# A change to a kernel

A Trainium2 kernel in raw Bass. Each change is traced through the code before it is run; then its result is given, and at the end why.

## The reference

~~~python
import numpy as np
import jax
import jax.numpy as jnp
def _softmax(x, axis=-1):
    return jax.nn.softmax(x, axis=axis)
def _gelu(x):
    return jax.nn.gelu(x, approximate=True)
def _silu(x):
    return jax.nn.silu(x)
def _sigmoid(x):
    return jax.nn.sigmoid(x)
def _layernorm(x, axis=-1, eps=1e-5):
    m = jnp.mean(x, axis=axis, keepdims=True)
    v = jnp.var(x, axis=axis, keepdims=True)
    return (x - m) / jnp.sqrt(v + eps)
def _scatter_add(tgt, idx, src, axis=0):
    return tgt.at[idx].add(src)
def _segment_sum(src, seg, n):
    return jax.ops.segment_sum(src, seg, n)
kernel_name = 'mk_adj_preln_d1_adj_128_10e8f1'
def setup_inputs(seed: int = 0):
    np.random.seed(seed)
    _w = jnp.asarray
    def _rec_inputs():
        import jax
        import jax.numpy as jnp
        _gk = jax.random.key(seed)
        x = -0.000929 + 1 * jax.random.normal(jax.random.fold_in(_gk, 1), (8192, 128), jnp.float32)
        _a = jax.random.bernoulli(jax.random.fold_in(_gk, 2), 0.000488281, (8192, 8192))
        adj = _a.astype(jnp.int32)
        return x, adj
    x, adj = _rec_inputs()
    def _L0_gnn_setup():
        import jax, jax.numpy as jnp
        import numpy as np
        NEG_INF = -9000000000000000.0
        ALPHA = 0.2
        key = jax.random.key(seed)
        k1, k2, k3, k4 = jax.random.split(key, 4)
        N, F_in, F_out = (8192, 128, 128)
        x = jax.random.normal(k1, (N, F_in), dtype=jnp.float32)
        adj = jax.random.randint(k2, (N, N), 0, 2, dtype=jnp.int32)
        W = jax.random.normal(k3, (F_in, F_out), dtype=jnp.float32) * (1.0 / np.sqrt(F_in))
        a = jax.random.normal(k4, (2 * F_out, 1), dtype=jnp.float32) * (1.0 / np.sqrt(2 * F_out))
        return {'x': x, 'adj': adj, 'W': W, 'a': a}
    _L0_gnn_all = _L0_gnn_setup()
    _L0_gnn_in = {k: v for k, v in _L0_gnn_all.items() if k in ('W', 'a', )}
    del _L0_gnn_all
    return {
        "x": x,
        "adj": adj,
        "L0_gnn_W": _L0_gnn_in["W"],
        "L0_gnn_a": _L0_gnn_in["a"],
    }
def reference(x, adj, L0_gnn_W, L0_gnn_a):
    import jax
    import jax.numpy as jnp
    def _L0_gnn_ref(x, adj, W, a):
        import jax, jax.numpy as jnp
        import numpy as np
        NEG_INF = -9000000000000000.0
        ALPHA = 0.2
        h = x @ W
        F_out = h.shape[1]
        a_src = a[:F_out, 0]
        a_dst = a[F_out:, 0]
        s_src = h @ a_src
        s_dst = h @ a_dst
        e = jax.nn.leaky_relu(s_src[:, None] + s_dst[None, :], negative_slope=ALPHA)
        e = jnp.where(adj > 0, e, jnp.float32(NEG_INF))
        attention = jax.nn.softmax(e, axis=1)
        h_prime = attention @ h
        return h_prime
    h = jnp.maximum(_layernorm(x, axis=-1), 0.0)
    x = x + _L0_gnn_ref(h, adj, L0_gnn_W, L0_gnn_a)
    return x
_drawn_inputs = setup_inputs
def setup_inputs(seed=0):
    import zlib
    import numpy as np
    out = dict(_drawn_inputs(seed))
    spreads = {}
    factors = {}
    for name, (base, spread) in spreads.items():
        noise = np.random.default_rng([zlib.crc32(name.encode()), seed]).standard_normal(out[name].shape)
        drawn = base * np.exp(spread * noise) if base else spread * noise
        out[name] = jnp.asarray(drawn.astype(out[name].dtype))
    for name, factor in factors.items():
        out[name] = (out[name] * factor).astype(out[name].dtype)
    return out
~~~

## The kernel

This version passes the check below. Parts that the changes do not touch are left out, as marked.

~~~python
import concourse.bass as bass
from concourse import mybir
from contextlib import ExitStack
P = 128
N = 8192
F = 128
TILES = N // P
QUARTER = TILES // 4
FOUR = 4
FOURS = TILES // FOUR
BATCH = 2
BATCHES = TILES // BATCH
# ... lines 13 to 28 stand in the diff
S_COL, D_COL = F, F + 1
REC = WIDE + 4
REC_S, REC_NODE, REC_ONE = WIDE, WIDE + 1, WIDE + 2
EPS = 1e-5
# ... lines 33 to 40 stand in the diff
        self.sem, self.base, self.n, self.total = sem, credit, 0, credit
    def add(self, ins):
        ins.then_inc(self.sem, 1)
        self.n += 1
        return self.value()
# ... lines 46 to 54 left out
def gat_kernel(nc, x, adj, W, a, out):
    f32, bf16 = mybir.dt.float32, mybir.dt.bfloat16
    i32, u32 = mybir.dt.int32, mybir.dt.uint32
    ALU, ACT, AX = mybir.AluOpType, mybir.ActivationFunctionType, mybir.AxisListType
    table = nc.dram_tensor("table", (N, ROW), f32).ap()
    ctx = ExitStack()
    with ctx:
        def sb(name, shape, dt):
            return ctx.enter_context(nc.sbuf_tensor(name, shape, dt))
# ... lines 64 to 86 stand in the diff
        node0 = sb("node0", [P, BATCH], i32)
        ident = sb("ident", [P, P], f32)
# ... lines 89 to 102 stand in the diff
        fence = sb("fence", [P, 1], f32)
        pool_fence = sb("pool_fence", [P, 1], f32)
        rest = sb("rest", [P, BIT_COLS], f32)
        words = sb("words", [P, BATCH, WIDE], f32)
        wi = [sb(f"wi{k}", [P, BATCH, WIDE], i32) for k in range(3)]
# ... lines 108 to 119 left out
        wide_base = sb("wide_base", [P, 1], f32)
        pos = sb("pos", [P, BATCH], f32)
        one_hot = sb("one_hot", [P, BATCH, P], f32)
        unfit = sb("unfit", [P, 4, BATCH], f32)
        unfit_top = sb("unfit_top", [P, 1], f32)
# ... lines 125 to 131 stand in the diff
        weight = sb("weight", [P, BATCH, SLOTS], f32)
        m4 = sb("m4", [P, BATCH], f32)
        l4 = sb("l4", [P, BATCH], f32)
        alone = sb("alone", [P, BATCH], f32)
        w_rec = sb("w_rec", [P, REC], f32)
        w_gathered = sb("w_gathered", [P, WIDE, ROW], f32)
        w_index = sb("w_index", [P, WIDE + 1], u32)
        w_valid = sb("w_valid", [P, WIDE], f32)
        w_tmp = sb("w_tmp", [P, 3, WIDE], f32)
# ... lines 141 to 167 stand in the diff
        records_closed, records_read = sem("records_closed"), sem("records_read")
        w_index_ready, w_gathers, w_logits, w_exp, w_out_ready, w_stored = (
            sem("w_index_ready"), sem("w_gathers"), sem("w_logits"), sem("w_exp"), sem("w_out_ready"), sem("w_stored"))
        unfit_ready, unfit_summed, verdict = sem("unfit_ready"), sem("unfit_summed"), sem("verdict")
        dn_diag, dn_bcast, dn_adj, dn_x, dn_h, dn_out = (
            sem("dn_diag"), sem("dn_bcast"), sem("dn_adj"), sem("dn_x"), sem("dn_h"), sem("dn_out"))
        dn_row, dn_step, dn_sum, pool_step = sem("dn_row"), sem("dn_step"), sem("dn_sum"), sem("pool_step")
        keys_made, a_loaded = sem("keys_made"), sem("a_loaded")
        dn_max, dn_exp, dn_blk, dn_tr, dn_pt, dn_mm, dn_o = (
            sem("dn_max"), sem("dn_exp"), sem("dn_blk"), sem("dn_tr"), sem("dn_pt"), sem("dn_mm"), sem("dn_o"))
        block = ctx.enter_context(nc.Block())
        @block.sync
        def _(sp):
            for k in range(4):
# ... lines 182 to 204 stand in the diff
            with sp.If(unfit_nodes > 0):
                sp.nop().then_inc(dn_out, 16)
                with sp.Fori(0, TILES) as t:
                    sp.wait_ge(dn_o, t + 1)
                    sp.dma_start(dense_adj, adj[bass.ts(t, P), :]).then_inc(dn_adj, 16)
                    sp.dma_start(x_row, x[bass.ts(t, P), :]).then_inc(dn_x, 16)
                    with sp.Fori(0, TILES // 4) as j:
                        sp.wait_ge(dn_mm, t * (TILES // 4) + j + 1)
                        sp.dma_start(h_blk, table[bass.ts(j, 4 * P), 0:F].rearrange("(b p) f -> p b f", p=P)).then_inc(dn_h, 16)
                    sp.wait_ge(dn_o, t + 2)
                    sp.dma_start(out[bass.ts(t, P), :], o_row).then_inc(dn_out, 16)
                sp.wait_ge(dn_out, 16 * (TILES + 1))
        @block.gpsimd
        def _(pool):
            nc.gpsimd.iota(diff, [[1, P]], base=0, channel_multiplier=-1).then_inc(iotas, 1)
            nc.gpsimd.iota(column, [[1, P]], base=1, channel_multiplier=0).then_inc(iotas, 1)
            nc.gpsimd.iota(node0[:], [[P, BATCH]], base=0, channel_multiplier=1).then_inc(iotas, 1)
            nc.gpsimd.iota(key_parts[:, 0, :], [[0, 2], [1, 256]], base=0, channel_multiplier=0).then_inc(iotas, 1)
# ... lines 223 to 237 stand in the diff
                    if not first:
                        pool.wait_ge(out_ready, i - BUFS + 1)
                    pool.wait_ge(index_ready, i + 1)
                    pool.wait_ge(pool_step, i + 1)
                    nc.gpsimd.tensor_tensor(pool_fence[:], pool_fence[:], pool_fence[:], ALU.add).then_inc(pool_step, 1)
                    for b in range(BATCH):
                        for k in range(SLOTS):
                            nc.gpsimd.indirect_dma_start(
                                g_view[buf][:, b, k, :], None, table,
                                bass.IndirectOffsetOnAxis(index[:, buf, b, k:k + 1], 0),
                                bounds_check=N - 1, oob_is_err=False).then_inc(gathers_done[buf], 16)
            def wide_gather(g):
                pool.wait_ge(w_index_ready, g + 1)
                for k in range(WIDE):
                    nc.gpsimd.indirect_dma_start(
                        w_gathered[:, k, :], None, table, bass.IndirectOffsetOnAxis(w_index[:, k:k + 1], 0),
                        bounds_check=N - 1, oob_is_err=False).then_inc(w_gathers, 16)
                nc.gpsimd.indirect_dma_start(
# ... lines 256 to 263 stand in the diff
                    bounds_check=N - 1, oob_is_err=False).then_inc(w_stored, 16)
            gather_batches(0, first=True)
# ... lines 266 to 275 stand in the diff
        def _(act):
            act.dma_start(w_ext[:, 0:F], W).then_inc(w_loaded, 16)
            for k in (0, 1):
                act.dma_start(a_sb[:, k:k + 1], a[k * F:(k + 1) * F, :]).then_inc(a_loaded, 16)
            act.wait_ge(w_transposed, 1)
# ... lines 281 to 339 stand in the diff
            with act.If(unfit_nodes > 0):
                act.nop().then_inc(dn_pt, 1)
                with act.Fori(0, TILES) as t:
                    act.wait_ge(dn_max, t + 1)
                    nc.scalar.activation(dense_e, dense_e, ACT.Exp, bias=cols[:, 0:1], accum_out=cols[:, 1:2]
                                         ).then_inc(dn_exp, 1)
                    act.wait_ge(dn_exp, t + 1)
                    with act.Fori(0, TILES // 4) as j:
                        act.wait_ge(dn_tr, t * (TILES // 4) + j + 1)
# ... lines 349 to 354 left out
        def _(dve):
            done = Count(dve_step)
            def settled():
                dve.wait_ge(dve_step, done.value())
            def fenced():
                settled()
                done.add(nc.vector.memset(fence[:], 0.0))
            v = nc.vector
            done.add(v.memset(ones[:], 1.0))
            done.add(v.memset(ones_b[:], 1.0))
            done.add(v.memset(zeros[:], 0.0))
# ... lines 366 to 372 stand in the diff
            done.add(v.tensor_copy(column_1[:], column))
            settled()
            v.memset(rec[:], 1.0).then_inc(const_made, 1)
            def statistics(k):
                first_tile = k * QUARTER
                dve.wait_ge(x_loaded[k], 16)
                for half in (0, 1):
                    settled()
                    for b in range(QUARTER // 2):
                        done.add(v.bn_stats(stats[:, b], x_all[:, first_tile + half * (QUARTER // 2) + b, :]))
                    settled()
                    for b in range(QUARTER // 2):
# ... lines 385 to 461 stand in the diff
                done.add(v.tensor_scalar(wi[0][:], words[:], float(BIT_COLS), None, ALU.mult))
                settled()
                done.add(v.tensor_scalar(wi[1][:], wi[0][:], BIT_COLS - 1, None, ALU.bitwise_and))
                done.add(v.tensor_scalar(wi[2][:], wi[0][:], 9, None, ALU.arith_shift_right))
# ... lines 466 to 509 left out
            def place_wide(i):
# ... lines 511 to 515 left out
                for b in range(BATCH):
                    ins = v.tensor_scalar(one_hot[:, b], column_1[:], pos[:, b:b + 1], None, ALU.is_equal)
# ... lines 518 to 539 left out
            def weighted_sum(i, par, gathered_times):
# ... lines 541 to 545 left out
                done.add(v.tensor_scalar(alone[:], l4[:], 0.5, None, ALU.is_lt))
                done.add(v.tensor_scalar(m4[:], l4[:], 0.5, None, ALU.max))
                settled()
# ... lines 549 to 581 stand in the diff
                fenced()
                remove_words(1)
                dve.wait_ge(words_read, i * BATCH + 2)
                fenced()
                second_words(1)
                settled()
                decode(i, buf)
                if lagging:
                    weighted_sum(i - LAG, (buf - LAG) % BUFS, q + (buf >= LAG))
                place_wide(i)
            def main_round(q, first=False):
                for buf in range(BUFS):
                    step(q, buf, not (first and buf < LAG))
            def wide_index(g):
                dve.wait_ge(records_closed, g + 1)
                if g:
                    dve.wait_ge(w_stored, 16 * g)
# ... lines 599 to 605 stand in the diff
                settled()
                done.add(v.scalar_tensor_tensor(w_index[:, 0:WIDE], w_rec[:, 0:WIDE], -float(EXP_BIAS), w_tmp[:, 0],
# ... lines 608 to 611 left out
            def wide_sum(g):
# ... lines 613 to 629 left out
                for k in range(WIDE):
                    settled()
                    ins = v.scalar_tensor_tensor(w_x[:], w_gathered[:, k, 0:F], w_tmp[:, 2, k:k + 1], w_x[:], ALU.mult, ALU.add)
                    if k < WIDE - 1:
                        done.add(ins)
                ins.then_inc(w_out_ready, 1)
            def main_rounds(lo, hi):
                with dve.Fori(lo, hi) as q:
                    done.enter(q - lo, BUFS * DVE_STEPS)
                    main_round(q)
                    done.leave(hi - lo)
# ... lines 641 to 646 stand in the diff
            wide_index(1)
            for i in range(BATCHES - LAG, BATCHES):
                logits(i, i % BUFS, ROUNDS)
                weighted_sum(i, i % BUFS, ROUNDS)
            wide_sum(1)
            settled()
            v.tensor_scalar(unfit_top[:], unfit_all[:], 0.0, None, ALU.is_gt).then_inc(unfit_ready, 1)
            dve.wait_ge(unfit_summed, 1)
            v.tensor_copy(unfit_n[:], banks[:, 4, 0:1]).then_inc(verdict, 1)
# ... lines 656 to 696 left out
        def _(pe):
            mm = nc.tensor.matmul
            pe.wait_ge(const_made, 1)
            pe.wait_ge(w_loaded, 16)
            nc.tensor.transpose(banks[:, 6, 0:P], w_ext[:, 0:F], ident[:]).then_inc(w_transposed, 1)
            pe.wait_ge(w_copied, 1)
            pe.wait_ge(a_loaded, 32)
# ... lines 704 to 710 stand in the diff
                    ins = nc.tensor.transpose(banks[:, par, b * P:(b + 1) * P], normed[par][:, b], ident[:])
                ins.then_inc(transposed, 1)
            def project(g, par):
                pe.wait_ge(relu_ready, g + 1)
                if not starts(g):
                    pe.wait_ge(rows_ready, g - 1)
                for b in range(FOUR):
                    at = b % 2 * ROW
                    ins = mm(banks[:, 2 + 2 * par + b // 2, at:at + ROW], relu_t[par][:, b], w_ext[:], start=True, stop=True)
# ... lines 720 to 727 left out
            project_pair(0)
# ... lines 729 to 747 stand in the diff
                pe.wait_ge(wide_flagged, i + 1)
                if not starts_int(i):
                    pe.wait_ge(one_hot_ready, i)
                for b in range(BATCH):
                    mm(banks[:, 2, b:b + 1], before[:], is_wide[:, b:b + 1], start=True, stop=(b == 0))
                    for c in range(b):
                        mm(banks[:, 2, b:b + 1], ones_b[:], is_wide[:, c:c + 1], start=False, stop=(c == b - 1))
                for b in range(BATCH):
                    ins = mm(banks[:, 2, BATCH:BATCH + 1], ones_b[:], is_wide[:, b:b + 1], start=(b == 0), stop=(b == BATCH - 1))
                ins.then_inc(prefix_ready, 1)
            def add_records(i):
                pe.wait_ge(one_hot_ready, i + 1)
# ... lines 760 to 786 stand in the diff
            pe.wait_ge(verdict, 1)
            unfit_nodes = pe.value_load(unfit_n[0:1, 0:1], min_val=0, max_val=N)
            with pe.If(unfit_nodes > 0):
# ... lines 790 to 797 left out
                with pe.Fori(0, TILES) as t:
                    pe.wait_ge(dn_o, t + 1)
                    mm(banks[:, 5, 0:F], ones[:], d_diag, start=True, stop=False)
                    with pe.Fori(0, TILES // 4) as j:
                        at = t * (TILES // 4) + j
                        pe.wait_ge(dn_blk, at + 1)
                        pe.wait_ge(dn_pt, at + 1)
                        for b in range(4):
                            ins = nc.tensor.transpose(banks[:, 4, b * P:(b + 1) * P], e_blk[:, b], ident[:])
# ... lines 807 to 809 left out
                        for b in range(4):
                            ins = mm(banks[:, 5, 0:F], p_t[:, b], h_blk[:, b], start=False, stop=False)
                        ins.then_inc(dn_mm, 1)
                    mm(banks[:, 5, 0:F], ones[:], d_diag, start=False, stop=True).then_inc(dn_sum, 1)
def starts(g):
    return isinstance(g, int) and g < 2
def starts_int(i):
    return isinstance(i, int) and i == 0
# ... lines 818 to 830 left out
~~~

## The check

Each version is built for the chip and then run in the instruction-level simulator with its race detector on. The run must end, and the outputs must be finite and agree with the reference within bounds. A version can fail by a data race, a semaphore race, a deadlock, NaN or inf, wrong values, a read of memory that it has not written, or a refusal by the build. The simulator fills memory that was never written with NaN and refuses most reads of bytes that still belong to an earlier tile. The race detector takes semaphore waits and drains, with what follows from them, as order. Queue order serves between TensorE's matmuls and transposes, except in the row-tile case below; on another engine it does not order a compute instruction's write after an earlier compute instruction's read, whatever the distance. It also counts as data races, when nothing orders them, two engines on one PSUM bank and 32-partition quadrant, reads included; two matmuls from different row tiles of one tiling mode into one bank and quadrant; and two Pool instructions in which different Q7 cores both read or both write the same 16 partitions, the cores being counted from each operand's start partition. A wait on an engine's compute instruction covers its earlier compute instructions. Most reads of SBUF or PSUM bytes last written under another tensor's name are refused, padding included.

## Change 1, to the kernel above

~~~diff
--- before.py
+++ after.py
@@ -13,16 +13,16 @@
 BUFS = 4
 LAG = 2
 ROUNDS = BATCHES // BUFS
-UNITS = 8
-UNIT_STEPS = UNITS // (BATCH * 2)
 GROUPS = 2
 GROUP_ROUNDS = ROUNDS // GROUPS
+GROUP_BATCHES = BATCHES // GROUPS
 BIT_COLS = 512
 BITS = N // BIT_COLS
 HALVES = 2
+UNITS = BATCH * HALVES
 HALF = N // HALVES
 HALF_BITS = BITS // HALVES
-AHEAD = 5
+STORE_LAG = 6
 SLOTS = 8
 WIDE = 16
 ROW = F + 2
@@ -33,8 +33,8 @@
 ALPHA = 0.2
 MASKED = 9e15
 EXP_BIAS = 127 * BIT_COLS
-DVE_STEPS = 72
-ROW_BUFS = 8
+DVE_STEPS = 73
+MAGIC = 0x5F3759DF
 SKIP = 100000.0
 class Count:
     def __init__(self, sem, credit=0):
@@ -64,23 +64,20 @@
         def sem(name):
             return ctx.enter_context(nc.semaphore(name))
         adj_buf = sb("adj_buf", [P, UNITS, HALF], i32)
+        mask_buf = sb("mask_buf", [P, UNITS, HALF], bf16)
         gathered = sb("gathered", [P, BUFS, BATCH * SLOTS * ROW], f32)
-        mask_buf = sb("mask_buf", [P, HALVES, HALF], bf16)
-        x_all = gathered[:, :, :].rearrange("p a n -> p (a n)")[:, 0:N].rearrange("p (t f) -> p t f", f=F)
         g_view = [gathered[:, buf, :].rearrange("p (b k n) -> p b k n", b=BATCH, k=SLOTS) for buf in range(BUFS)]
-        work = mask_buf[:, :, :].rearrange("p h n -> p (h n)").bitcast(f32)
-        normed = [work[:, 512 * k:512 * k + 512].rearrange("p (b f) -> p b f", b=FOUR) for k in (0, 1)]
-        relu_t = [work[:, 1024 + 512 * k:1536 + 512 * k].rearrange("p (b f) -> p b f", b=FOUR) for k in (0, 1)]
-        spare = adj_buf[:, UNITS - 2:, :].rearrange("p u n -> p (u n)").bitcast(f32)
-        rows = [spare[:, k * FOUR * ROW:(k + 1) * FOUR * ROW].rearrange("p (b n) -> p b n", b=FOUR) for k in range(ROW_BUFS)]
+        rows_all = gathered[:, :, :].rearrange("p a (t n) -> p (a t) n", n=ROW)
+        x_all = sb("x_all", [P, TILES, F], f32)
+        work = sb("work", [P, 4, FOUR, F], f32)
+        normed, relu_t = [work[:, 0], work[:, 1]], [work[:, 2], work[:, 3]]
         e_blk, p_t = normed[0], relu_t[0]
-        h_blk = work[:, 2048:2560].rearrange("p (b f) -> p b f", b=FOUR)
+        h_blk = x_all[:, 0:FOUR, :]
         x_row, o_row, d_diag = normed[1][:, 0, :], normed[1][:, 1, :], normed[1][:, 2, :]
-        flat = adj_buf[:, :, :].rearrange("p u n -> p (u n)")
-        dense_adj = flat[:, 0:N]
-        dense_d = flat[:, N:2 * N].bitcast(f32)
-        dense_e = flat[:, 2 * N:3 * N].bitcast(f32)
-        dense_m = flat[:, 3 * N:4 * N].bitcast(f32)
+        dense_adj = adj_buf[:, 0:2, :].rearrange("p u n -> p (u n)")
+        dense_d = adj_buf[:, 2:4, :].rearrange("p u n -> p (u n)").bitcast(f32)
+        dense_e = mask_buf[:, :, :].rearrange("p u n -> p (u n)").bitcast(f32)
+        dense_m = gathered[:, :, :].rearrange("p a n -> p (a n)")[:, 0:N]
         w_ext = sb("w_ext", [P, ROW], f32)
         a_sb = sb("a_sb", [P, 2], f32)
         column_1 = sb("column_1", [P, P], f32)
@@ -89,14 +86,17 @@
         ones = sb("ones", [P, P], f32)
         ones_b = sb("ones_b", [P, P], bf16)
         before = sb("before", [P, P], bf16)
-        bit_ident = sb("bit_ident", [P, HALF_BITS, P], bf16)
+        bit_ident = sb("bit_ident", [P, BITS, P], bf16)
+        minus_half = sb("minus_half", [P, 1], f32)
         key_rows = sb("key_rows", [P, BIT_COLS], bf16)
         stats = sb("stats", [P, QUARTER // 2, 6], f32)
         mv_all = sb("mv_all", [P, TILES, 2], f32)
-        std = sb("std", [P, TILES], f32)
         rstd = sb("rstd", [P, TILES], f32)
-        newton = sb("newton", [P, QUARTER], f32)
-        eps = sb("eps", [P, 1], f32)
+        nbias = sb("nbias", [P, TILES], f32)
+        newton = sb("newton", [P, 2, QUARTER], f32)
+        r_sums = sb("r_sums", [P, FOURS], f32)
+        r_sum = sb("r_sum", [P, 1], f32)
+        r_sum_cols = sb("r_sum_cols", [P, P], f32)
         var_e = sb("var_e", [P, TILES], f32)
         mean_h = sb("mean_h", [P, F], f32)
         sd_all = sb("sd_all", [P, TILES, 2], f32)
@@ -125,7 +125,6 @@
         zeros = sb("zeros", [P, REC], f32)
         unfit_all = sb("unfit_all", [P, 1], f32)
         unfit_n = sb("unfit_n", [P, 1], i32)
-        x_out = sb("x_out", [P, BUFS, BATCH, F], f32)
         e = sb("e", [P, BATCH, SLOTS], f32)
         e2 = sb("e2", [P, BATCH, SLOTS], f32)
         prob = sb("prob", [P, BATCH, SLOTS], f32)
@@ -141,27 +140,26 @@
         w_x = sb("w_x", [P, F], f32)
         w_m = sb("w_m", [P, 2], f32)
         cols = sb("cols", [P, 4], f32)
-        w_t = x_out[:, 0, 0]
-        diff, column = x_out[:, 1, 0].bitcast(i32), x_out[:, 1, 1].bitcast(i32)
-        row_sum = x_out[:, 2:4].rearrange("p a b f -> p (a b) f")
         w_flat = w_gathered[:, :, :].rearrange("p k n -> p (k n)")
         key_parts = w_flat[:, 0:2 * BIT_COLS].bitcast(i32).rearrange("p (a n) -> p a n", a=2)
         key_tmp = w_flat[:, 2 * BIT_COLS:3 * BIT_COLS]
+        diff, column, w_t = [w_flat[:, 3 * BIT_COLS + k * P:3 * BIT_COLS + (k + 1) * P] for k in range(3)]
+        diff, column = diff.bitcast(i32), column.bitcast(i32)
         banks = ctx.enter_context(nc.psum_tensor("banks", [P, 8, 512], f32))
         dve_step = sem("dve_step")
         x_loaded = [sem(f"x_loaded{k}") for k in range(4)]
         w_loaded, iotas, const_made = sem("w_loaded"), sem("iotas"), sem("const_made")
         w_transposed, w_copied, wa_made, w_ready = sem("w_transposed"), sem("w_copied"), sem("wa_made"), sem("w_ready")
-        var_made, std_made, normed_ready, transposed = sem("var_made"), sem("std_made"), sem("normed_ready"), sem("transposed")
-        relu_ready, projected, rows_ready, summed = sem("relu_ready"), sem("projected"), sem("rows_ready"), sem("summed")
-        rows_stored = [sem(f"rows_stored{k}") for k in range(ROW_BUFS)]
-        mean_summed, mean_ready = sem("mean_summed"), sem("mean_ready")
+        rstd_ready, normed_act, normed_pool, transposed = (
+            sem("rstd_ready"), sem("normed_act"), sem("normed_pool"), sem("transposed"))
+        relu_ready, projected, rows_ready, sd_ready = sem("relu_ready"), sem("projected"), sem("rows_ready"), sem("sd_ready")
+        rows_stored = [sem(f"rows_stored{k}") for k in range(4)]
+        r_summed, mean_ready = sem("r_summed"), sem("mean_ready")
         adj_loaded = [sem(f"adj_loaded{u}") for u in range(UNITS)]
         mask_ready, half_packed, words_read = sem("mask_ready"), sem("half_packed"), sem("words_read")
         index_ready = sem("index_ready")
         gathers_done = [sem(f"gathers_done{k}") for k in range(BUFS)]
-        x_tile = [sem(f"x_tile{k}") for k in range(BUFS)]
-        out_stored = [sem(f"out_stored{k}") for k in range(BUFS)]
+        out_stored = [sem(f"out_stored{g}") for g in range(GROUPS)]
         logits_ready, exp_ready, out_ready = sem("logits_ready"), sem("exp_ready"), sem("out_ready")
         wide_flagged, prefix_ready, one_hot_ready, records_added = (
             sem("wide_flagged"), sem("prefix_ready"), sem("one_hot_ready"), sem("records_added"))
@@ -182,23 +180,35 @@
                 sp.dma_start(x_all[:, k * QUARTER:(k + 1) * QUARTER, :],
                              x[k * QUARTER * P:(k + 1) * QUARTER * P, :].rearrange("(t p) f -> p t f", p=P)
                              ).then_inc(x_loaded[k], 16)
-            def load_unit(n, u):
-                sp.dma_start(adj_buf[:, u, :], adj[bass.ds((n * (UNITS // HALVES) + u // HALVES) * P, P),
+            def load_unit(i, u):
+                sp.dma_start(adj_buf[:, u, :], adj[bass.ds((i * BATCH + u // HALVES) * P, P),
                                                    u % HALVES * HALF:(u % HALVES + 1) * HALF]).then_inc(adj_loaded[u], 16)
+            def load_batch(i):
+                for u in range(UNITS):
+                    sp.wait_ge(mask_ready, (i - 1) * UNITS + u + 1)
+                    load_unit(i, u)
+            def store_batch(i, group):
+                sp.wait_ge(out_ready, i + 1)
+                sp.dma_start(out[bass.ds(i * (BATCH * P), BATCH * P), :].rearrange("(b p) f -> p b f", p=P),
+                             x_all[:, bass.ds(i * BATCH, BATCH), :]).then_inc(out_stored[group], 16)
             for u in range(UNITS):
-                if u >= 2:
-                    sp.wait_ge(adj_loaded[u - 2], 16)
-                if u == UNITS - 2:
-                    for k in range(ROW_BUFS):
-                        sp.wait_ge(rows_stored[k], 16 * (FOURS // ROW_BUFS))
-                    sp.wait_ge(summed, FOURS + 1)
                 load_unit(0, u)
-            with sp.Fori(1, N * N // (UNITS * P * HALF)) as n:
-                for u in range(UNITS):
-                    sp.wait_ge(mask_ready, n * UNITS + u + 1 - AHEAD)
-                    load_unit(n, u)
-            for buf in range(BUFS):
-                sp.wait_ge(out_stored[buf], 16 * ROUNDS)
+            for k in range(4):
+                sp.wait_ge(rows_ready, (k + 1) * (FOURS // 4))
+                sp.dma_start(table[k * QUARTER * P:(k + 1) * QUARTER * P, :].rearrange("(t p) n -> p t n", p=P),
+                             rows_all[:, k * QUARTER:(k + 1) * QUARTER, :]).then_inc(rows_stored[k], 16)
+            with sp.Fori(1, STORE_LAG) as i:
+                load_batch(i)
+            with sp.Fori(STORE_LAG, GROUP_BATCHES + STORE_LAG) as i:
+                load_batch(i)
+                store_batch(i - STORE_LAG, 0)
+            with sp.Fori(GROUP_BATCHES + STORE_LAG, BATCHES) as i:
+                load_batch(i)
+                store_batch(i - STORE_LAG, 1)
+            for i in range(BATCHES - STORE_LAG, BATCHES):
+                store_batch(i, 1)
+            for g in range(GROUPS):
+                sp.wait_ge(out_stored[g], 16 * GROUP_BATCHES)
             sp.wait_ge(w_stored, 16 * GROUPS)
             sp.wait_ge(verdict, 1)
             unfit_nodes = sp.value_load(unfit_n[0:1, 0:1], min_val=0, max_val=N)
@@ -223,15 +233,22 @@
             nc.gpsimd.iota(key_parts[:, 1, :], [[1, 2], [0, 256]], base=0, channel_multiplier=0).then_inc(iotas, 1)
             nc.gpsimd.memset(w_x[:], 0.0).then_inc(iotas, 1)
             nc.gpsimd.memset(pool_fence[:], 0.0).then_inc(pool_step, 1)
-            nc.gpsimd.memset(row_sum, 0.0).then_inc(summed, 1)
-            with pool.Fori(0, FOURS // ROW_BUFS) as q:
-                for k in range(ROW_BUFS):
-                    pool.wait_ge(rows_ready, ROW_BUFS * q + k + 1)
-                    pool.wait_ge(summed, ROW_BUFS * q + k + 1)
-                    nc.gpsimd.tensor_tensor(row_sum, row_sum, rows[k][:, :, 0:F], ALU.add).then_inc(summed, 1)
-            for k in range(ROW_BUFS):
-                pool.wait_ge(rows_stored[k], 16 * (FOURS // ROW_BUFS))
-            pool.wait_ge(normed_ready, FOURS)
+            def normalize(g, par):
+                pool.wait_ge(rstd_ready, (g * FOUR) // QUARTER + 1)
+                if g >= 2:
+                    pool.wait_ge(transposed, g - 1)
+                for b in (2, 3):
+                    t = g * FOUR + b
+                    ins = nc.gpsimd.tensor_scalar(normed[par][:, b], x_all[:, t, :], mv_all[:, t, 0:1], rstd[:, t:t + 1],
+                                                  ALU.subtract, ALU.mult)
+                ins.then_inc(normed_pool, 1)
+            for g in range(FOURS):
+                normalize(g, g % 2)
+            pool.wait_ge(rows_ready, FOURS)
+            nc.gpsimd.tensor_copy(sd_all[:], rows_all[:, :, S_COL:ROW]).then_inc(sd_ready, 1)
+            for k in range(4):
+                pool.wait_ge(rows_stored[k], 16)
+            pool.wait_ge(sd_ready, 1)
             def gather_batches(q, first=False):
                 for buf in range(BUFS):
                     i = BUFS * q + buf
@@ -256,8 +273,7 @@
                     w_x[:], None, x, bass.IndirectOffsetOnAxis(w_index[:, WIDE:WIDE + 1], 0),
                     bounds_check=N - 1, oob_is_err=False).then_inc(w_gathers, 16)
             def wide_store(g):
-                for buf in range(BUFS):
-                    pool.wait_ge(out_stored[buf], 16 * GROUP_ROUNDS * (g + 1))
+                pool.wait_ge(out_stored[g], 16 * GROUP_BATCHES)
                 pool.wait_ge(w_out_ready, g + 1)
                 nc.gpsimd.indirect_dma_start(
                     out, bass.IndirectOffsetOnAxis(w_index[:, WIDE:WIDE + 1], 0), w_x[:], None,
@@ -266,10 +282,10 @@
             with pool.Fori(1, GROUP_ROUNDS) as q:
                 gather_batches(q)
             wide_gather(0)
-            gather_batches(GROUP_ROUNDS)
+            with pool.Fori(GROUP_ROUNDS, ROUNDS - 1) as q:
+                gather_batches(q)
             wide_store(0)
-            with pool.Fori(GROUP_ROUNDS + 1, ROUNDS) as q:
-                gather_batches(q)
+            gather_batches(ROUNDS - 1)
             wide_gather(1)
             wide_store(1)
         @block.scalar
@@ -281,59 +297,60 @@
             nc.scalar.copy(w_t, banks[:, 6, 0:P]).then_inc(w_copied, 1)
             act.wait_ge(wa_made, 1)
             nc.scalar.copy(w_ext[:, S_COL:ROW], banks[:, 7, 0:2]).then_inc(w_ready, 1)
-            def take_std(k):
-                act.wait_ge(var_made, k + 1)
-                mine = slice(k * QUARTER, (k + 1) * QUARTER)
-                nc.scalar.activation(std[:, mine], var_e[:, mine], ACT.Sqrt).then_inc(std_made, 1)
+            def normalize(g, par):
+                act.wait_ge(rstd_ready, (g * FOUR) // QUARTER + 1)
+                if g >= 2:
+                    act.wait_ge(transposed, g - 1)
+                for b in (0, 1):
+                    t = g * FOUR + b
+                    ins = nc.scalar.activation(normed[par][:, b], x_all[:, t, :], ACT.Identity,
+                                               bias=nbias[:, t:t + 1], scale=rstd[:, t:t + 1])
+                ins.then_inc(normed_act, 1)
             def relu_rows(g, par):
                 act.wait_ge(transposed, g + 1)
-                if not starts(g):
+                if g >= 2:
                     act.wait_ge(projected, g - 1)
-                nc.scalar.activation(relu_t[par], banks[:, par, :].rearrange("p (b f) -> p b f", b=FOUR), ACT.Relu
-                                     ).then_inc(relu_ready, 1)
-            def store_rows(g):
-                act.wait_ge(rows_ready, g + 1)
-                act.dma_start(table[g * FOUR * P:(g + 1) * FOUR * P, :].rearrange("(b p) n -> p b n", p=P),
-                              rows[g % ROW_BUFS]).then_inc(rows_stored[g % ROW_BUFS], 16)
-            take_std(0)
-            for k in range(4):
-                if k < 3:
-                    take_std(k + 1)
-                for g in range(k * (QUARTER // FOUR), (k + 1) * (QUARTER // FOUR)):
-                    relu_rows(g, g % 2)
-                    if g:
-                        store_rows(g - 1)
-            store_rows(FOURS - 1)
-            def load_x(i, par, earlier):
-                if not isinstance(earlier, int) or earlier > 0:
-                    act.wait_ge(out_stored[par], 16 * earlier)
-                act.dma_start(x_out[:, par], x[bass.ds(i * (BATCH * P), BATCH * P), :].rearrange("(b p) f -> p b f", p=P)
-                              ).then_inc(x_tile[par], 16)
-            def softmax_and_store(i, par):
+                nc.scalar.activation(relu_t[par].rearrange("p b f -> p (b f)"), banks[:, par, :], ACT.Relu,
+                                     accum_out=r_sums[:, g:g + 1]).then_inc(relu_ready, 1)
+            def take_rows(g, par):
+                act.wait_ge(projected, g + 1)
+                nc.scalar.copy(rows_all[:, g * FOUR:(g + 1) * FOUR, :].rearrange("p (u w) n -> p u (w n)", u=2),
+                               banks[:, 2 + 2 * par:4 + 2 * par, 0:2 * ROW]).then_inc(rows_ready, 1)
+            normalize(0, 0)
+            for g in range(FOURS):
+                if g + 1 < FOURS:
+                    normalize(g + 1, (g + 1) % 2)
+                relu_rows(g, g % 2)
+                if g:
+                    take_rows(g - 1, (g - 1) % 2)
+            take_rows(FOURS - 1, (FOURS - 1) % 2)
+            def mask(i, u):
+                act.wait_ge(adj_loaded[u], 16 * i + 16)
+                if not starts_int(i):
+                    act.wait_ge(half_packed, (i - 1) * UNITS + u + 1)
+                nc.scalar.activation(mask_buf[:, u], adj_buf[:, u], ACT.Sign, bias=minus_half[:]).then_inc(mask_ready, 1)
+            def softmax(i):
                 act.wait_ge(logits_ready, i + 1)
                 nc.scalar.activation(prob[:], e2[:], ACT.Exp).then_inc(exp_ready, 1)
-                act.wait_ge(out_ready, i + 1)
-                act.dma_start(out[bass.ds(i * (BATCH * P), BATCH * P), :].rearrange("(b p) f -> p b f", p=P),
-                              x_out[:, par]).then_inc(out_stored[par], 16)
-            def main_round(q, first=False):
-                for buf in range(BUFS):
-                    load_x(BUFS * q + buf, buf, q)
-                    if not (first and buf < LAG):
-                        softmax_and_store(BUFS * q + buf - LAG, (buf - LAG) % BUFS)
+            def batch(i, exp=True):
+                mask(i, 0)
+                if exp:
+                    softmax(i - 1 - LAG)
+                for u in range(1, UNITS):
+                    mask(i, u)
             def wide_softmax(g):
                 act.wait_ge(w_logits, g + 1)
                 nc.scalar.activation(w_tmp[:, 2], w_tmp[:, 0], ACT.Exp, bias=w_m[:, 0:1], accum_out=w_m[:, 1:2]
                                      ).then_inc(w_exp, 1)
-            act.wait_ge(mean_summed, 1)
-            main_round(0, first=True)
-            with act.Fori(1, GROUP_ROUNDS) as q:
-                main_round(q)
-            main_round(GROUP_ROUNDS)
+            for i in range(1 + LAG):
+                batch(i, exp=False)
+            with act.Fori(1 + LAG, GROUP_BATCHES + 1 + BUFS) as i:
+                batch(i)
             wide_softmax(0)
-            with act.Fori(GROUP_ROUNDS + 1, ROUNDS) as q:
-                main_round(q)
-            for i in range(BATCHES - LAG, BATCHES):
-                softmax_and_store(i, i % BUFS)
+            with act.Fori(GROUP_BATCHES + 1 + BUFS, BATCHES) as i:
+                batch(i)
+            for i in range(BATCHES - 1 - LAG, BATCHES):
+                softmax(i)
             wide_softmax(1)
             act.wait_ge(verdict, 1)
             unfit_nodes = act.value_load(unfit_n[0:1, 0:1], min_val=0, max_val=N)
@@ -366,7 +383,7 @@
             done.add(v.memset(wide_base[:], 1.0))
             done.add(v.memset(node_base[:], 0.0))
             done.add(v.memset(unfit_all[:], 0.0))
-            done.add(v.memset(gathered[:, BUFS - 1, N - (BUFS - 1) * BATCH * SLOTS * ROW:], 0.0))
+            done.add(v.memset(minus_half[:], -0.5))
             dve.wait_ge(iotas, 6)
             done.add(v.tensor_scalar(ident[:], diff, 0.0, None, ALU.is_equal))
             done.add(v.tensor_scalar(before[:], diff, 0.0, None, ALU.is_gt))
@@ -385,77 +402,51 @@
                         done.add(v.bn_aggr(mv_all[:, first_tile + half * (QUARTER // 2) + b, :], stats[:, b]))
                 settled()
                 mine = slice(first_tile, first_tile + QUARTER)
-                v.tensor_scalar(var_e[:, mine], mv_all[:, mine, 1], EPS, None, ALU.add).then_inc(var_made, 1)
-                dve.wait_ge(std_made, k + 1)
-                done.add(v.reciprocal(rstd[:, mine], std[:, mine]))
-                settled()
-                done.add(v.tensor_tensor(newton[:], rstd[:, mine], rstd[:, mine], ALU.mult))
-                settled()
-                done.add(v.tensor_tensor(newton[:], newton[:], var_e[:, mine], ALU.mult))
-                settled()
-                done.add(v.tensor_scalar(newton[:], newton[:], -0.5, 1.5, ALU.mult, ALU.add))
-                settled()
-                done.add(v.tensor_tensor(rstd[:, mine], rstd[:, mine], newton[:], ALU.mult))
-                settled()
-            def normalize(g):
-                if g >= 2:
-                    dve.wait_ge(transposed, g - 1)
-                for b in range(FOUR):
-                    t = g * FOUR + b
-                    ins = v.tensor_scalar(normed[g % 2][:, b], x_all[:, t, :], mv_all[:, t, 0:1], rstd[:, t:t + 1],
-                                          ALU.subtract, ALU.mult)
-                ins.then_inc(normed_ready, 1)
-            def take_rows(g):
-                dve.wait_ge(projected, g + 1)
-                if g >= ROW_BUFS:
-                    dve.wait_ge(summed, g - ROW_BUFS + 2)
-                    dve.wait_ge(rows_stored[g % ROW_BUFS], 16 * (g // ROW_BUFS))
-                first_bank = 2 + 2 * (g % 2)
-                pair = banks[:, first_bank:first_bank + 2, 0:2 * ROW]
-                done.add(v.tensor_copy(sd_all[:, g * FOUR:(g + 1) * FOUR, :].rearrange("p (u w) c -> p u w c", u=2),
-                                       pair.rearrange("p u (w n) -> p u w n", w=2)[:, :, :, S_COL:ROW]))
-                v.tensor_copy(rows[g % ROW_BUFS].rearrange("p (u w) n -> p u (w n)", u=2), pair).then_inc(rows_ready, 1)
-            statistics(0)
-            normalize(0)
-            normalize(1)
+                done.add(v.tensor_scalar(var_e[:, mine], mv_all[:, mine, 1], EPS, None, ALU.add))
+                settled()
+                guess = newton[:, 0].bitcast(i32)
+                done.add(v.tensor_scalar(guess, var_e[:, mine].bitcast(i32), 1, None, ALU.arith_shift_right))
+                settled()
+                done.add(v.tensor_scalar(rstd[:, mine].bitcast(i32), guess, -1.0, float(MAGIC), ALU.mult, ALU.add))
+                for _ in range(4):
+                    settled()
+                    done.add(v.tensor_tensor(newton[:, 0], rstd[:, mine], rstd[:, mine], ALU.mult))
+                    settled()
+                    done.add(v.tensor_tensor(newton[:, 1], newton[:, 0], var_e[:, mine], ALU.mult))
+                    settled()
+                    done.add(v.tensor_scalar(newton[:, 0], newton[:, 1], -0.5, 1.5, ALU.mult, ALU.add))
+                    settled()
+                    done.add(v.tensor_tensor(rstd[:, mine], rstd[:, mine], newton[:, 0], ALU.mult))
+                settled()
+                v.scalar_tensor_tensor(nbias[:, mine], mv_all[:, mine, 0], -1.0, rstd[:, mine], ALU.mult, ALU.mult
+                                       ).then_inc(rstd_ready, 1)
             for k in range(4):
-                if k < 3:
-                    statistics(k + 1)
-                for g in range(k * (QUARTER // FOUR), (k + 1) * (QUARTER // FOUR)):
-                    if g + 2 < FOURS:
-                        normalize(g + 2)
-                    take_rows(g)
-            for c in range(HALF_BITS):
-                done.add(v.tensor_scalar(bit_ident[:, c], ident[:], float(1 << c), None, ALU.mult))
+                statistics(k)
+            for c in range(BITS):
+                done.add(v.tensor_scalar(bit_ident[:, c], ident[:], float(1 << c) / 2, None, ALU.mult))
             done.add(v.tensor_scalar(key_tmp, key_parts[:, 0], ident[:, 0:1], 1.0 / BIT_COLS, ALU.mult, ALU.mult))
             settled()
             done.add(v.tensor_scalar(rest[:], key_parts[:, 1], ident[:, 1:2], 256.0 / BIT_COLS, ALU.mult, ALU.mult))
             settled()
             done.add(v.tensor_tensor(key_tmp, key_tmp, rest[:], ALU.add))
             settled()
-            done.add(v.tensor_scalar(fence[:], ident[:, 2:3], -float(1 << (BITS - 1)), None, ALU.mult))
+            done.add(v.tensor_scalar(fence[:], ident[:, 2:3], -0.5, None, ALU.mult))
             settled()
             v.tensor_scalar(key_rows[:], key_tmp, fence[:, 0:1], None, ALU.add).then_inc(keys_made, 1)
+            dve.wait_ge(relu_ready, FOURS)
+            done.add(v.tensor_reduce(r_sum[:], r_sums[:], AX.X, ALU.add))
+            settled()
+            v.tensor_scalar(r_sum_cols[:], ones[:], r_sum[:, 0:1], None, ALU.mult).then_inc(r_summed, 1)
+            dve.wait_ge(mean_ready, 1)
+            done.add(v.tensor_scalar(mean_h[:], banks[:, 0, 0:F], 1.0 / N, None, ALU.mult))
             dve.wait_ge(keys_made, 1)
+            dve.wait_ge(w_ready, 1)
             done.add(v.memset(w_gathered[:], 0.0))
-            dve.wait_ge(projected, FOURS)
-            dve.wait_ge(mean_summed, 1)
-            done.add(v.tensor_scalar(mean_h[:], banks[:, 6, 0:F], 1.0 / N, None, ALU.mult))
-            def compare(i, buf, b, h, words_of=None):
-                unit = i * (BATCH * HALVES) + b * HALVES + h
-                u = (buf * BATCH * HALVES + b * HALVES + h) % UNITS
-                dve.wait_ge(adj_loaded[u], 16 * (q_of[0] * (BUFS // UNIT_STEPS) + buf // UNIT_STEPS) + 16)
-                if not (starts_int(i) and b == 0):
-                    dve.wait_ge(half_packed, unit - 1)
-                if words_of is not None:
-                    dve.wait_ge(half_packed, 2 * (i * BATCH + words_of) + 2)
-                settled()
-                v.tensor_scalar(mask_buf[:, h], adj_buf[:, u], 0.0, float(1 << h * HALF_BITS),
-                                ALU.is_gt, ALU.mult).then_inc(mask_ready, 1)
+            dve.wait_ge(sd_ready, 1)
             def first_words(b):
-                done.add(v.max(words[:, b, 0:8], banks[:, b % 2]))
+                done.add(v.max(words[:, b, 0:8], banks[:, 6 + b]))
             def remove_words(b):
-                v.match_replace(rest[:], words[:, b, 0:8], banks[:, b % 2], -float(1 << BITS)).then_inc(words_read, 1)
+                v.match_replace(rest[:], words[:, b, 0:8], banks[:, 6 + b], -float(1 << BITS)).then_inc(words_read, 1)
             def second_words(b):
                 done.add(v.max(words[:, b, 8:16], rest[:]))
             def decode(i, par):
@@ -549,33 +540,28 @@
                 done.add(v.reciprocal(l4[:], m4[:]))
                 settled()
                 done.add(v.tensor_tensor(weight[:], weight[:], l4[:].unsqueeze(2).to_broadcast([P, BATCH, SLOTS]), ALU.mult))
-                dve.wait_ge(x_tile[par], 16 * gathered_times)
+                at = [x_all[:, bass.ds(i * BATCH + b, 1), :].rearrange("p a f -> p (a f)") for b in range(BATCH)]
                 for b in range(BATCH):
-                    done.add(v.scalar_tensor_tensor(x_out[:, par, b], mean_h[:], alone[:, b:b + 1], x_out[:, par, b],
-                                                    ALU.mult, ALU.add))
+                    done.add(v.scalar_tensor_tensor(at[b], mean_h[:], alone[:, b:b + 1], at[b], ALU.mult, ALU.add))
                 for k in range(SLOTS):
                     settled()
                     for b in range(BATCH):
-                        ins = v.scalar_tensor_tensor(x_out[:, par, b], g_view[par][:, b, k, 0:F], weight[:, b, k:k + 1],
-                                                     x_out[:, par, b], ALU.mult, ALU.add)
+                        ins = v.scalar_tensor_tensor(at[b], g_view[par][:, b, k, 0:F], weight[:, b, k:k + 1], at[b],
+                                                     ALU.mult, ALU.add)
                         if k < SLOTS - 1 or b < BATCH - 1:
                             done.add(ins)
                 ins.then_inc(out_ready, 1)
-            q_of = [0]
             def step(q, buf, lagging):
                 i = BUFS * q + buf
-                q_of[0] = q
-                compare(i, buf, 0, 0)
-                compare(i, buf, 0, 1)
-                compare(i, buf, 1, 0)
-                compare(i, buf, 1, 1, words_of=0)
+                dve.wait_ge(half_packed, i * UNITS + HALVES)
+                fenced()
                 first_words(0)
                 if lagging:
                     logits(i - LAG, (buf - LAG) % BUFS, q + (buf >= LAG))
                 fenced()
                 remove_words(0)
                 dve.wait_ge(words_read, i * BATCH + 1)
-                dve.wait_ge(half_packed, 2 * (i * BATCH + 1) + 2)
+                dve.wait_ge(half_packed, i * UNITS + UNITS)
                 fenced()
                 second_words(0)
                 first_words(1)
@@ -599,7 +585,6 @@
                 settled()
                 v.tensor_copy(w_rec[:], banks[:, 3, 0:REC]).then_inc(records_read, 1)
                 dve.wait_ge(records_read, g + 1)
-                done.add(v.memset(wide_base[:], 1.0))
                 done.add(v.tensor_scalar(w_tmp[:, 0], w_rec[:, 0:WIDE], float(EXP_BIAS), SKIP, ALU.is_lt, ALU.mult))
                 done.add(v.tensor_scalar(w_valid[:], w_rec[:, 0:WIDE], float(EXP_BIAS), None, ALU.is_ge))
                 done.add(v.tensor_scalar(w_m[:, 0:1], w_rec[:, REC_ONE:REC_ONE + 1], -SKIP, SKIP, ALU.mult, ALU.add))
@@ -641,6 +626,7 @@
             main_round(0, first=True)
             main_rounds(1, GROUP_ROUNDS)
             wide_index(0)
+            done.add(v.memset(wide_base[:], 1.0))
             main_round(GROUP_ROUNDS)
             wide_sum(0)
             main_rounds(GROUP_ROUNDS + 1, ROUNDS)
@@ -704,7 +690,8 @@
             mm(banks[:, 7, 0:2], w_t, a_sb[:], start=True, stop=True).then_inc(wa_made, 1)
             pe.wait_ge(w_ready, 1)
             def transpose_rows(g, par):
-                pe.wait_ge(normed_ready, g + 1)
+                pe.wait_ge(normed_act, g + 1)
+                pe.wait_ge(normed_pool, g + 1)
                 if not starts(g):
                     pe.wait_ge(relu_ready, g - 1)
                 for b in range(FOUR):
@@ -729,19 +716,19 @@
             with pe.Fori(1, FOURS // 2 - 1) as q:
                 project_pair(q)
             project_pair(FOURS // 2 - 1, last=True)
-            pe.wait_ge(summed, FOURS + 1)
-            for b in range(FOUR):
-                ins = mm(banks[:, 6, 0:F], ones[:], row_sum[:, b], start=(b == 0), stop=(b == FOUR - 1))
-            ins.then_inc(mean_summed, 1)
+            pe.wait_ge(r_summed, 1)
+            mm(banks[:, 0, 0:F], r_sum_cols[:], w_ext[:, 0:F], start=True, stop=True).then_inc(mean_ready, 1)
+            pe.wait_ge(rows_ready, FOURS)
             pe.wait_ge(keys_made, 1)
-            def pack(i, b, h):
-                pe.wait_ge(mask_ready, i * (BATCH * HALVES) + b * HALVES + h + 1)
+            def pack(i, u):
+                b, h = u // HALVES, u % HALVES
+                pe.wait_ge(mask_ready, i * UNITS + u + 1)
                 if h == 0:
-                    if not (starts_int(i) and b < 2):
-                        pe.wait_ge(words_read, i * BATCH + b - 1)
-                    mm(banks[:, b % 2], ones_b[0:3, :], key_rows[0:3, :], start=True, stop=False)
+                    if not starts_int(i):
+                        pe.wait_ge(words_read, (i - 1) * BATCH + b + 1)
+                    mm(banks[:, 6 + b], ones_b[0:3, :], key_rows[0:3, :], start=True, stop=False)
                 for c in range(HALF_BITS):
-                    ins = mm(banks[:, b % 2], bit_ident[:, c], mask_buf[:, h, c * BIT_COLS:(c + 1) * BIT_COLS],
+                    ins = mm(banks[:, 6 + b], bit_ident[:, h * HALF_BITS + c], mask_buf[:, u, c * BIT_COLS:(c + 1) * BIT_COLS],
                              start=False, stop=(h == 1 and c == HALF_BITS - 1))
                 ins.then_inc(half_packed, 1)
             def count_wide(i):
@@ -760,27 +747,35 @@
                 for b in range(BATCH):
                     ins = mm(banks[:, 3, 0:REC], one_hot[:, b], rec[:, b], start=False, stop=False)
                 ins.then_inc(records_added, 1)
-            def main_round(q):
-                for i in (BUFS * q + buf for buf in range(BUFS)):
-                    for b in range(BATCH):
-                        for h in range(HALVES):
-                            pack(i, b, h)
-                    count_wide(i)
-                    add_records(i)
+            def batch(i):
+                pack(i, 0)
+                count_wide(i - 1)
+                for u in range(1, UNITS):
+                    pack(i, u)
+                add_records(i - 1)
             def open_records():
                 mm(banks[:, 3, 0:REC], ones[:], zeros[:, 0:REC], start=True, stop=False)
             def close_records():
                 mm(banks[:, 3, 0:REC], ones[:], zeros[:, 0:REC], start=False, stop=True).then_inc(records_closed, 1)
+            for u in range(UNITS):
+                pack(0, u)
             open_records()
-            main_round(0)
-            with pe.Fori(1, GROUP_ROUNDS) as q:
-                main_round(q)
+            batch(1)
+            with pe.Fori(2, GROUP_BATCHES) as i:
+                batch(i)
+            i = GROUP_BATCHES
+            pack(i, 0)
+            count_wide(i - 1)
+            add_records(i - 1)
             close_records()
+            for u in range(1, UNITS):
+                pack(i, u)
             pe.wait_ge(records_read, 1)
             open_records()
-            main_round(GROUP_ROUNDS)
-            with pe.Fori(GROUP_ROUNDS + 1, ROUNDS) as q:
-                main_round(q)
+            with pe.Fori(GROUP_BATCHES + 1, BATCHES) as i:
+                batch(i)
+            count_wide(BATCHES - 1)
+            add_records(BATCHES - 1)
             close_records()
             pe.wait_ge(unfit_ready, 1)
             mm(banks[:, 4, 0:1], ones[:], unfit_top[:], start=True, stop=True).then_inc(unfit_summed, 1)
~~~

### Trace

1. Inventory, in diff order.
- Constants: UNITS 8 to 4, GROUP_BATCHES 32, STORE_LAG 6, DVE_STEPS 73, MAGIC; AHEAD and ROW_BUFS go.
- Buffers: mask_buf [P,4,4096] bf16; own x_all and work; rows_all is a view of gathered; dense views move; bit_ident has 16 entries; minus_half, nbias, r_sums, r_sum, r_sum_cols are new; x_out goes; diff, column, w_t move into w_gathered.
- Semaphores: rstd_ready, normed_act, normed_pool, sd_ready, r_summed, four rows_stored, out_stored per group.
- SP: table stores, adj loads per batch, output stores from x_all.
- Pool: half of normalize, sd_all copy, later wide_store(0).
- ACT: the other half of normalize, relu with a sum, take_rows, Sign masks, softmax one batch later.
- DVE: integer-seeded rsqrt, mean from r_sum, words from banks 6 and 7, sums into x_all, moved wide_base memset.
- PE: mean matmul in bank 0, pack in 6+b, count and add delayed by one batch.

2. Space and views. Per partition adj_buf falls from 131072 to 65536 bytes. mask_buf gains 16384, x_all 32768, work 8192, bit_ident 2048; x_out frees 4096. The sum falls. rows_all needs 64·130 = 8320 floats, and gathered has 4·2080 = 8320. w_flat holds 2080 and the last view ends at 1536+384 = 1920. dense_e is 4·4096 bf16, or 8192 floats.

3. Is the removed memset of gathered's tail a NaN risk when an out-of-range gather index skips its write? take_rows writes `rows_all[:, g * FOUR:(g + 1) * FOUR, :]` for g 0 to 15, all 8320 columns, under the same tensor. The bytes are finite before any gather.

4. Do first gathers overwrite rows still in use? Pool waits `rows_ready, FOURS`, copies sd_all, then waits each rows_stored at 16 and `sd_ready, 1`. ACT's writes, SP's reads and Pool's own read are all finished. The same waits put the whole table in DRAM first.

5. rsqrt. var_e's bits shift right by one on int32, then guess·(-1)+0x5F3759DF runs in fp32. Near var 1 the guess is about 5.3e8, so rounding is tens of units in the bit pattern, a tiny relative seed error. Four Newton steps remove it. Each step has settled() between producer and consumer. nbias = -mean·rstd carries rstd_ready, so ACT's and Pool's reads follow every earlier DVE write, and DVE had waited x_loaded[k].

6. Front pipeline. ACT writes normed blocks 0,1 and Pool 2,3; `transposed, g - 1` frees the parity, and PE waits both counters. With g = 2: normalize(2) needs transposed 1; relu(2) needs transposed 3 and projected 1; take_rows(1) needs projected 2. project(2) needs rows_ready 1, given by take_rows(0) after relu(1). The order inside project_pair is left out; the printed waits only refer to groups already served. Banks 0/1 and pairs 2-3/4-5 alternate under relu_ready and rows_ready.

7. Mean. r_sums column g sums 512 nodes for one feature per partition. r_sum_cols repeats r_sum along columns, so the product with W is the column sum of h on every partition, scaled by 1/N. Bank 0 is written after r_summed, itself after relu_ready 16, so ACT no longer reads it.

8. Does Sign change the packed word? Masks are ±1 and weights 2^c/2, giving bits − 32767.5; the key row now adds −0.5 where it added −32768. The result is bits − 32768 + key, the old word. Steps of 1/512 up to 32768 need 24 bits, so fp32 holds them. 16384 and 0.5 are exact in bf16. minus_half is set before rstd_ready, which ACT has waited for.

9. Mask ring. mask(i,u) waits adj_loaded[u] 16i+16 and half_packed (i−1)·4+u+1. The reload waits mask_ready (i−1)·4+u+1. For i = 1, u = 0: both thresholds are 1. One load per semaphore is in flight, so no shared count is ambiguous.

10. Word banks. DVE reads bank 6 after half_packed 4i+2 and bank 7 after 4i+4. pack(i+1,0) waits words_read 2i+1 and pack(i+1,2) waits 2i+2. The PSUM collision rule goes by bank and quadrant; these waits separate PE and DVE in each bank.

11. Is there a cycle from the delay? Step i needs count_wide(i), which follows pack(i+1,0), which needs mask(i+1,0) and words_read 2i+1 from step i's earlier part. Step i's weighted_sum(i−2) needs softmax(i−2), issued after mask(i+1,0). logits(i−2) comes after half_packed 4i+2 and the gathers of batch i−2. SP's load of i+1 is behind store i−6, which step i−4 supplies. No edge returns.

12. Group edge. PE runs pack(32,0), count_wide(31), add_records(31), close; no record of batch 32 enters before reopening, as add_records(32) is in batch(33). ACT's loop ends at i = 36 with softmax(33), the last one steps 32 to 35 need, and mask(36,0) lets count_wide(35) run; then wide_softmax(0). Pool's wide_gather(0) precedes gather(32), and DVE's wide_index(0) precedes step 32. wide_store(0) after round 14 waits out_stored[0] 512, complete at SP i = 37. Round 15 follows.

13. Tail. ACT's loop ends with softmax(60), then 61 to 63. PE does count and add for 63. SP stores 0-31, 32-57, 58-63; both groups total 512.

14. x_all reuse. DVE's first write follows relu_ready 16 and sd_ready, so ACT's and Pool's normalize reads are done. Each batch slot is then updated by one weighted_sum and stored after out_ready i+1. The dense h_blk load comes after both out_stored waits.

15. Step count. compare had no done.add; the new step adds one fenced(), 72 to 73. The moved wide_base memset follows `records_read`, a wait covering place_wide(31)'s reads, and step 32 opens with fenced(). Lines 608 to 611 are left out.

16. w_gathered's clear: w_t's last reader is PE before w_ready, diff and column were read by DVE earlier, key_tmp before keys_made; all three are waited for.

17. Operands: Pool touches no PSUM, and its tensor_scalar starts at partition 0. The dynamic slices of x_all on DVE and in SP's DMA are the least provable point; the Trainium skill does not say how many registers they cost.

18. Weighing: no printed line gives a fault. The riskiest access is the gather into gathered over rows_all, closed by `pool.wait_ge(rows_stored[k], 16)` with `pool.wait_ge(sd_ready, 1)`. The forecast is a pass, with residual doubt on dynamic addressing and unseen lines.

Verdict before the run: it passes the check (chance of passing: 80 in 100).

### Result

The version passed the check.

## Why change 1 passed

A near version deadlocked:

~~~text
DeadlockException: Deadlock detected!
simulate(): machine quiescent with 17 timeline(s) still parked — deadlock:
  Core 0: DVE waits for PE, PE waits for DVE.
  The program has branches, so an instruction said to be still to come may never run.
  Core 0: DVE is stuck at I-3634 (TensorScalarPtr, kernel.py:503): prefix_ready (Sem144) is 16 and must be >= 17. PE I-
~~~

From that version to this one:

~~~diff
--- before.py
+++ after.py
@@ -280,8 +280,8 @@
                     bounds_check=N - 1, oob_is_err=False).then_inc(w_stored, 16)
             gather_batches(0, first=True)
-            with pool.Fori(1, GROUP_ROUNDS + 1) as q:
+            with pool.Fori(1, GROUP_ROUNDS) as q:
                 gather_batches(q)
             wide_gather(0)
-            with pool.Fori(GROUP_ROUNDS + 1, ROUNDS - 1) as q:
+            with pool.Fori(GROUP_ROUNDS, ROUNDS - 1) as q:
                 gather_batches(q)
             wide_store(0)
@@ -345,8 +345,8 @@
             for i in range(1 + LAG):
                 batch(i, exp=False)
-            with act.Fori(1 + LAG, GROUP_BATCHES + 2 + BUFS) as i:
+            with act.Fori(1 + LAG, GROUP_BATCHES + 1 + BUFS) as i:
                 batch(i)
             wide_softmax(0)
-            with act.Fori(GROUP_BATCHES + 2 + BUFS, BATCHES) as i:
+            with act.Fori(GROUP_BATCHES + 1 + BUFS, BATCHES) as i:
                 batch(i)
             for i in range(BATCHES - 1 - LAG, BATCHES):
@@ -626,12 +626,9 @@
             main_round(0, first=True)
             main_rounds(1, GROUP_ROUNDS)
+            wide_index(0)
             done.add(v.memset(wide_base[:], 1.0))
             main_round(GROUP_ROUNDS)
-            wide_index(0)
-            step(GROUP_ROUNDS + 1, 0, True)
             wide_sum(0)
-            for buf in range(1, BUFS):
-                step(GROUP_ROUNDS + 1, buf, True)
-            main_rounds(GROUP_ROUNDS + 2, ROUNDS)
+            main_rounds(GROUP_ROUNDS + 1, ROUNDS)
             wide_index(1)
             for i in range(BATCHES - LAG, BATCHES):
@@ -765,7 +762,13 @@
             open_records()
             batch(1)
-            with pe.Fori(2, GROUP_BATCHES + 1) as i:
+            with pe.Fori(2, GROUP_BATCHES) as i:
                 batch(i)
+            i = GROUP_BATCHES
+            pack(i, 0)
+            count_wide(i - 1)
+            add_records(i - 1)
             close_records()
+            for u in range(1, UNITS):
+                pack(i, u)
             pe.wait_ge(records_read, 1)
             open_records()
~~~

The most breakable place is the edge between record groups. From the constants, BATCHES is 32 and GROUP_BATCHES is 16, so step 16 opens the second group. PE now issues count_wide one batch late: count_wide(16) stands in batch(17), behind `pe.wait_ge(records_read, 1)`. Only wide_index(0) on DVE raises records_read to 1.

In the near version DVE ran `main_round(GROUP_ROUNDS)` before `wide_index(0)`. Step 16 then waited for the 17th prefix_ready, while PE waited for records_read. The message, cut off before it names PE's semaphore, agrees: `prefix_ready (Sem144) is 16 and must be >= 17`, with DVE and PE waiting on each other.

The passing version puts `wide_index(0)` ahead of `main_round(GROUP_ROUNDS)`. That call needs records_closed 1. PE reaches it through pack(16,0), count_wide(15) and add_records(15), which need ACT's mask(16,0) and step 15's results (words_read 31, one_hot_ready 16), nothing from step 16. After records_read, PE issues batch(17) and step 16 gets its prefix. The deciding rule comes from the code: each engine issues its queue in order, so a wait must not stand ahead of what its provider needs.

On a chip. No chip run of this version is shown, and a pass in the simulator leaves that open.

The trace in hindsight. The forecast was right. Step 12 places wide_index(0) before the next group's first step, but never ties records_read to prefix_ready; step 11's "No edge returns" omits that edge.

Step 1: "GROUP_BATCHES 32"; it is 16.
Step 12: "pack(32,0), count_wide(31), add_records(31)" is 16, 15, 15; "i = 36 with softmax(33)" is 20 and 17; "gather(32)" is 16; "out_stored[0] 512" is 256; "SP i = 37" is 21; "after round 14" is 6, then round 7; "batch 32", "add_records(32)" and "step 32" are 16, "batch(33)" is 17, "steps 32 to 35" are 16 to 19, "mask(36,0)" and "count_wide(35)" are 20 and 19.
Step 13: "softmax(60), then 61 to 63" is 28, then 29 to 31; stores "0-31, 32-57, 58-63" are 0-15, 16-25, 26-31; "512" is 256; "count and add for 63" is for 31.
Step 15: "place_wide(31)'s reads" is 15; "step 32" is 16.

Steps 6 and 15 touch left-out lines. The pass settles step 17's dynamic-slice doubt for the check.

To carry over. When a change delays one engine's work by a batch, recompute which side of each group-closing wait that work now falls on, and check that the engine raising the awaited semaphore does not first need the delayed result.
